# A change to a kernel

A Trainium2 kernel in raw Bass. Each change is traced through the code before it is run; then its result is given, and at the end why.

## The inputs

From the reference program:

~~~python
kernel_name = 'mk_conv_attn_hybrid_d2_conv_nchw256_r2_5fb6e2'
~~~

The reference program's inputs, by name, type and shape:

~~~text
x: float32 [8, 128, 32, 32]
L0_conv_bn_gamma: float32 [128]
L0_conv_bn_beta: float32 [128]
L0_conv_bn_mean: float32 [128]
L0_conv_bn_var: float32 [128]
L0_conv_dw_w: float32 [128]
L0_conv_pw_w: float32 [384, 128]
L0_conv_out_w: float32 [128, 128]
L0_conv_out_b: float32 [128]
L1_attn_w_qkv: float32 [384, 128]
L1_attn_w_proj: float32 [128, 128]
L1_attn_qn_w: float32 [2]
L1_attn_kn_w: float32 [2]
L1_ffn_Wr: float32 [128, 8]
L1_ffn_br: float32 [8]
L1_ffn_W1: float32 [8, 128, 128]
L1_ffn_b1: float32 [8, 128]
L1_ffn_g1: float32 [8, 128]
L1_ffn_be1: float32 [8, 128]
L1_ffn_m1: float32 [8, 128]
L1_ffn_v1: float32 [8, 128]
L1_ffn_W2: float32 [8, 128, 128]
L1_ffn_b2: float32 [8, 128]
L1_ffn_g2: float32 [8, 128]
L1_ffn_be2: float32 [8, 128]
L1_ffn_m2: float32 [8, 128]
L1_ffn_v2: float32 [8, 128]
L1_ffn_Wo: float32 [8, 128, 128]
L1_ffn_bo: float32 [8, 128]
~~~

## The kernel

This version passes the check below. Parts that the changes do not touch are left out, as marked.

~~~python
from contextlib import ExitStack
import concourse.bass as bass
from concourse import mybir
F32 = mybir.dt.float32
BF16 = mybir.dt.bfloat16
I32 = mybir.dt.int32
ACT = mybir.ActivationFunctionType
ALU = mybir.AluOpType
AX_X = mybir.AxisListType.X
ds = bass.ds
P = 128
B = 8
H = W = 32
T = H * W
HALF = T // 2
NT = T // P
NH0 = 4
D0 = P // NH0
NH1 = P // 2
NHB = B * NH1
NE = 8
HG = 4
NG = NHB // HG
BN_EPS0 = 1e-5
LN_EPS = 1e-5
RMS_EPS = 1e-6
BN_EPS = 1e-3
# ... lines 28 to 31 left out
INC = 16
QS = 256
STEPS = T // QS
SUB = 8
TURN = 2 * STEPS * SUB
GK = W
# ... lines 38 to 67 left out
HR = P // HG
# ... lines 69 to 92 left out
VC = HALF // NT
# ... lines 94 to 116 left out
PARAMS = ["L1_ffn_b1", "L1_ffn_g1", "L1_ffn_be1", "L1_ffn_m1", "L1_ffn_v1",
          "L1_ffn_b2", "L1_ffn_g2", "L1_ffn_be2", "L1_ffn_m2", "L1_ffn_v2"]
VECTORS = ["L0_conv_bn_gamma", "L0_conv_bn_beta", "L0_conv_bn_mean", "L0_conv_bn_var",
           "L0_conv_dw_w", "L0_conv_out_b"]
NPR = NE * len(PARAMS) + len(VECTORS)
def hybrid_kernel(nc, a, out):
    x_v = a["x"].rearrange("b c h w -> c b (h w)")
# ... lines 124 to 130 left out
    with ExitStack() as ctx:
        def sb(name, shape, dt=F32):
            return ctx.enter_context(nc.sbuf_tensor(name, shape, dt))
        def sem(name):
            return ctx.enter_context(nc.semaphore(name))
        X = sb("X", [P, B, T])
        WT = sb("WT", [P, 8 * P])
        ident = sb("ident", [P, P])
        mean_w = sb("mean_w", [P, P])
        causal = sb("causal", [P, P])
        PT = sb("PT", [P, NPR])
# ... lines 142 to 150 left out
        class Cut:
            def __init__(self, at=0):
                self.at = at
            def __call__(self, shape, dt=F32):
# ... lines 155 to 165 left out
                names = [f"d{i}" for i in range(len(shape))]
                if len(shape) > 1:
                    ap = ap.rearrange("p (" + " ".join(names) + ") -> p " + " ".join(names),
                                      **dict(zip(names[1:], shape[1:])))
# ... lines 170 to 176 stand in the diff
        parts[0:2] = [cut([6, T], BF16) for _ in range(2)]
        rest0 = [cut([T]) for _ in range(2)]
        cut = Cut()
        E0 = [cut([NT, NH0, QS]) for _ in range(2)]
        K1, K2 = [[cut([NH0, T], BF16) for _ in range(2)] for _ in range(2)]
        Q1, Q2 = [[cut([NH0, HALF], BF16) for _ in range(2)] for _ in range(2)]
        V0 = [cut([T]) for _ in range(2)]
        RS = [cut([NH0, QS], BF16) for _ in range(2)]
        sums = cut([QS])
        rec = cut([QS])
        rec_rest = cut([QS])
        rec_parts = cut([3, QS], BF16)
        maxima = cut([2, NH0, GK], BF16)
        spread = cut([NT, P], BF16)
        window = cut([2 * GK - RB])
        identb = cut([P], BF16)
        cut = Cut()
        V1 = [cut([NT, VW])]
        Qs, Ks = [[cut([T], BF16) for _ in range(2)] for _ in range(2)]
# ... lines 196 to 199 left out
        staged = [cut([HALF]) for _ in range(STAGED)]
# ... lines 201 to 219 left out
        cut = Cut(64 * 1024)
        xc0, sq0 = [cut([T]) for _ in range(2)]
        cut = Cut(80 * 1024)
# ... lines 223 to 225 left out
        cut = Cut(104 * 1024)
# ... lines 227 to 230 left out
        cut = Cut(in_p)
        wB = cut([NE, T])
        h1 = [cut([HALF]) for _ in range(2)]
        cut = Cut(in_h)
        bias_w, wT = [cut([T]) for _ in range(2)]
        cut = Cut()
        h2_first = [cut([HALF]) for _ in range(10)]
        cut = Cut(in_v)
        h2_first += [cut([HALF]) for _ in range(6)]
        cut = Cut(in_pl)
        pieces = [cut([KP, HALF]) for _ in range(PIECES // 2)]
        W2, Wo = [cut([NE, P]) for _ in range(2)]
        cut = Cut()
        pieces += [cut([KP, HALF]) for _ in range(PIECES // 2)]
        cut = Cut(in_c_late)
        h2w = [cut([HALF]) for _ in range(2)]
        res = [cut([HALF]) for _ in range(2)]
# ... lines 248 to 250 left out
        h2 = [cut([HALF]) for _ in range(2)]
        ps = ctx.enter_context(nc.psum_tensor("ps", [P, 8 * HALF], F32))
        def bank(k, n=1):
            return ps[:, k * HALF:(k + n) * HALF]
        c_scale0, c_bias0, c_wq, c_ck, c_t = 0, 1, 2, 4, 6
        c_A1, c_B1, c_A2, c_B2, c_sd = 8, 16, 24, 32, 40
        def cv(c, n=1):
            return CV[:, c:c + n]
        def param(name):
            if name in PARAMS:
                k = NE * PARAMS.index(name)
                return PT[:, k:k + NE]
            k = NE * len(PARAMS) + VECTORS.index(name)
            return PT[:, k:k + 1]
        def wt(what):
            k, n = {"q0": (0, P), "k0": (P, P), "v0": (2 * P, P), "out": (3 * P, P),
# ... lines 267 to 273 stand in the diff
        a_bn, a_mm, a_hi, a_rest, a_lo = [sem(n) for n in ("a_bn", "a_mm", "a_hi", "a_rest", "a_lo")]
        a_stored = [sem(f"a_stored_{k}") for k in range(3)]
        k_loaded = [sem("k_loaded_even"), sem("k_loaded_odd")]
        raw_k_loaded = [sem("raw_k_loaded_even"), sem("raw_k_loaded_odd")]
        raw_q_loaded = [sem("raw_q_loaded_low"), sem("raw_q_loaded_high")]
# ... lines 279 to 281 left out
        b_raw, b_max, b_moved, b_guard = [sem(n) for n in ("b_raw_scores", "b_max", "b_max_turned", "b_guard")]
# ... lines 283 to 303 left out
        f_mm, f_dve, f_exp, f_set = [sem(n) for n in ("f_mm", "f_dve", "f_exp", "f_set")]
        f_gate = sem("f_gate_stored")
        f_wb = [sem(f"f_wb_loaded_{e}") for e in range(NE)]
        f_biased = sem("f_biased")
# ... lines 308 to 317 stand in the diff
        E_LOADS = 4
        MASKS = [sum(j == t for j, t in units) for units in QUADS]
        D_LOADS = 2 * HG
        def wait(eng, s, v):
            if isinstance(v, int) and v <= 0:
                return
            eng.wait_ge(s, v)
        def turns(eng, body, drained):
            for i in range(B // 2):
                body(i, range(TURN))
            for k in range(TAIL + 1):
                body(B // 2, range(k, k + 1))
                drained(k)
        def in_range(i, k, lag):
            if not isinstance(i, int):
# ... lines 333 to 338 stand in the diff
                return
            eng.wait_ge(rs_loaded[st % 2], i * (STEPS * RS_LOADS * INC) + (st // 2 + 1) * (RS_LOADS * INC))
        class Steps:
            def __init__(self, s, names):
                self.s, self.names = s, names
            def after(self, eng, i, name):
                wait(eng, self.s, i * len(self.names) + self.names.index(name) + 1)
# ... lines 346 to 376 left out
        def half(ap, th):
            return ap[:, th * HALF:(th + 1) * HALF]
        def flat(ap):
            return ap.rearrange("p n t -> p (n t)")
        def rows(dram, n, r, k):
            return dram[r:r + k, n, :, :, :].rearrange("r a h t -> (a h) r t")
# ... lines 383 to 399 stand in the diff
                sp.wait_ge(a_lo, b * 2 + 2)
                sp.dma_start(parts0[b].rearrange("k p t -> p k t"), parts[b % 3]).then_inc(a_stored[b % 3], INC)
            def load_k_part(b, par, tile, r, kind, loaded):
                src = parts0[ds(b, 1), kind].rearrange("o (n i) t -> i (o n) t", n=NH0)
                sp.dma_start(tile[par][D0 * r:D0 * (r + 1), :, :], src).then_inc(loaded[par], INC)
            def load_raw_k(b, par):
                for r, tile in enumerate((K1, K2)):
                    load_k_part(b, par, tile, r, 3, raw_k_loaded)
            def load_rest_k(b, par):
                for tile, r, kind in ((K1, 1, 4), (K1, 2, 3), (K2, 0, 5), (K2, 2, 4)):
# ... lines 410 to 413 left out
            def load_q_part(b, th, tile, r, kind, loaded):
                src = parts0[ds(b, 1), kind, :, th * HALF:(th + 1) * HALF].rearrange("o (n i) t -> i (o n) t", n=NH0)
                sp.dma_start(tile[th][D0 * r:D0 * (r + 1), :, :], src).then_inc(loaded[th], INC)
            def load_raw_q(b, th):
                for r in range(2):
                    load_q_part(b, th, Q1, r, 0, raw_q_loaded)
            def load_rest_q(b, th):
                for tile, r, kind in ((Q1, 2, 1), (Q2, 2, 1), (Q2, 1, 2), (Q2, 0, 0)):
                    load_q_part(b, th, tile, r, kind, q_loaded)
            def load_q(b, th):
                load_raw_q(b, th)
# ... lines 425 to 427 left out
            def feed(i, last=False):
                for st in range(2 * STEPS):
                    g = i * (2 * STEPS) + st
                    par, q = st // STEPS, st % STEPS
                    b, sub = i * 2 + par, i * TURN + par * (TURN // 2)
                    if not (last and par == 1) and q == 1:
                        sp.wait_ge(b_qk, sub * 2 + 2 * SUB * (STEPS // 2))
                        load_q(b + 1, 0)
                    for r, part_made in enumerate((b_rhi, b_rmid, b_rlo)):
                        sp.wait_ge(part_made, g + 1)
                        for n in range(NH0):
                            sp.dma_start(RS[st % 2][GK * r:GK * (r + 1), n, :], rec_parts[GK * n:GK * (n + 1), r, :])\
                                .then_inc(rs_loaded[st % 2], INC)
                    if not (last and par == 1) and q == 2:
                        sp.wait_ge(b_qk, sub * 2 + TURN)
                        load_q(b + 1, 1)
                    first_image = isinstance(i, int) and i == 0 and par == 0
                    if q == 0 and not first_image and not (last and par == 1):
                        sp.wait_ge(b_qk, sub * 2)
# ... lines 447 to 462 stand in the diff
            load_k(1, 1)
            for i in range(B // 2):
                feed(i, last=i == B // 2 - 1)
            def store_stacks(n):
                for d in range(2):
                    q, k, r = hi_plane(d), hi_plane(2 + d), 6 * d
                    sp.dma_start(rows(qstack, n, r, 3), planes[:, q:q + 1, :].to_broadcast([P, 3, HALF]))\
                        .then_inc(c_stored, INC)
                    sp.dma_start(rows(qstack, n, r + 3, 2), planes[:, q + 1:q + 2, :].to_broadcast([P, 2, HALF]))\
# ... lines 472 to 503 left out
            for what, first, count in (("hi", 0, 3), ("mid", 3, 2)):
                for d in range(2):
                    C0A.after(sp, 0, f"{what}{d}")
                    plane = hi_plane(d) + (what == "mid")
                    sp.dma_start(rows(qstack, 0, 6 * d + first, count),
                                 planes0[:, plane:plane + 1, :].to_broadcast([P, count, HALF])).then_inc(c_stored, INC)
# ... lines 510 to 557 left out
            for e in range(NE):
                sp.dma_start(wB[:, e, :], gate[e:e + 1, :].to_broadcast([P, T])).then_inc(f_wb[e], INC)
# ... lines 560 to 575 left out
        def _(pool):
            pool.memset(ident[:, :], 0.0).then_inc(ident_set, 1)
# ... lines 578 to 616 left out
            def pool_b(i, only=None):
                for par in range(2) if only is None else [only]:
# ... lines 619 to 622 left out
                    else:
                        wait(pool, rs_loaded[1], i * (RS_LOADS * INC))
# ... lines 625 to 629 left out
            def pool_c0():
                def squares(k):
                    C0A.after(pool, 0, f"s{2 * k + 1}")
                    pool.tensor_tensor(xn0_h[k], xn0_h[k], spare0, ALU.add).then_inc(c0_pool, 1)
# ... lines 634 to 660 left out
            def pool_root(steps, n, p, t_sem, first, v, y, t):
                first()
                for j in (1, 2, 3):
# ... lines 664 to 669 left out
                    pool.tensor_scalar(t, t, -0.5, 1.5, ALU.mult, ALU.add).then_inc(t_sem, 1)
# ... lines 671 to 674 left out
            def pool_c(n):
# ... lines 676 to 681 left out
                for j, last in enumerate(("ssq", "ssk")):
# ... lines 683 to 687 left out
                    pool.tensor_tensor(xn_h[j], xn_h[j], scratch[j], ALU.add).then_inc(c_pool, 1)
# ... lines 689 to 691 left out
                for k, to in enumerate((spare, xn_h[1])):
                    pool.tensor_tensor(to, nrm[k], nrm[2 + k], ALU.mult).then_inc(c_pool, 1)
                CG.after(pool, m, "p1")
                pool.tensor_tensor(spare, spare, xn_h[1], ALU.add).then_inc(c_pool, 1)
# ... lines 696 to 705 left out
                if n + 1 < B:
                    pool_c(n + 1)
                if n:
                    pool_e(n - 1)
# ... lines 710 to 723 stand in the diff
            act.activation(wt("out"), w[:, 3 * P:4 * P], ACT.Copy).then_inc(w_copied, 1)
# ... lines 725 to 732 stand in the diff
                for k in range(2):
                    act.wait_ge(a_mm, b * 3 + k + 1)
                    act.activation(parts[par][:, 3 * k, :], bank(2 * k, 2), ACT.Copy).then_inc(a_hi, 1)
                act.wait_ge(a_mm, b * 3 + 3)
# ... lines 737 to 742 left out
            def act_b(i, subs):
                for k in subs:
                    K = i * TURN + k
                    if k % SUB == L_OUT % SUB and in_range(i, k, L_OUT):
                        g0 = (k - L_OUT) // SUB
                        act.wait_ge(b_pv, i * TURN + (g0 + 1) * SUB)
                        act.activation(Yall[:, ds(i * 2 + g0 // STEPS, 1), (g0 % STEPS) * QS:(g0 % STEPS + 1) * QS]
                                       .rearrange("p o t -> p (o t)"), bank(6)[:, 0:QS], ACT.Copy).then_inc(b_out, 1)
                    if k % NH0 == 0 and in_range(i, k, L_MOVE):
                        c = (k - L_MOVE) % TURN
                        q = c // SUB % STEPS
                        at = (q % 2) * QS + c // NH0 % 2 * P
                        act.wait_ge(b_moved, i * (TURN // NH0) + k // NH0)
# ... lines 756 to 758 left out
                    if k % SUB == 2 and in_range(i, k, L_SUM + SUB):
                        g = i * (2 * STEPS) + (k - L_SUM - SUB) // SUB
                        act.wait_ge(b_sum, g * SUB + SUB)
                        wait(act, b_rec, g)
                        act.activation(sums, bank(7)[:, 0:QS], ACT.Copy).then_inc(b_summed, 1)
                    if k % SUB == 3 and in_range(i, k, L_SUM + SUB + 1):
                        st = (k - L_SUM - SUB - 1) // SUB
                        act.wait_ge(b_rec, i * (2 * STEPS) + st + 1)
# ... lines 767 to 772 left out
                    if in_range(i, k, L_EXP):
# ... lines 774 to 777 left out
                        for hp in range(2):
                            act.wait_ge(b_qk, K * 2 + (hp + 1 - 2 * L_EXP))
                            wait(act, b_pv, K + (1 - L_EXP - 2 * SUB))
                            act.activation(E0[c // SUB % 2][:, c % SUB, 2 * hp:2 * hp + 2, :].rearrange("p n q -> p (n q)"),
                                           bank(2 + hp), ACT.Exp, scale=SCALE0).then_inc(b_exp, 1)
            def act_c0(k):
# ... lines 784 to 800 left out
                elif k == 9:
                    for j in range(2):
                        C0D.after(act, 0, f"v{'qk'[j]}")
                        act.activation(xn0_h[j], xn0_h[j], ACT.Sqrt).then_inc(c0_act, 1)
                    C0P.after(act, 0, "va")
                    act.activation(dev0, variances(bank(2), 0, NT), ACT.Sqrt, bias=eps_c[:, 0:1]).then_inc(c0_act, 1)
                elif k == 12:
                    for j, to in enumerate((spare0, sq0_h[0])):
                        C0D.after(act, 0, f"n{j}")
                        act.activation(to, nrm0[j], ACT.Abs, scale=cv(c_ck + j)).then_inc(c0_act, 1)
# ... lines 811 to 836 left out
            for f in range(NG * NC):
                act.wait_ge(d_qk, f + 1)
                wait(act, d_pv, (BPC * f + BPC - 1 - RING) // HG + 1)
                at = f % PRING * CW
                act.activation(PR1[:, at:at + CW], bank(BPC * (f % 2), BPC), ACT.Exp).then_inc(d_exp, 1)
            def relu1(p, k):
# ... lines 843 to 849 left out
                wait(act, g_h2, n - 1)
                act.activation(h1[k % 2], x, ACT.Relu, bias=cv(c_B1 + e), scale=cv(c_A1 + e)).then_inc(g_r1, 1)
            def relu2(p, k, to):
                n, e = p * (2 * NE) + k, k % NE
                act.wait_ge(g_h2, n + 1)
                act.activation(to, bank(2 + k % 2), ACT.Relu, bias=cv(c_B2 + e), scale=cv(c_A2 + e)).then_inc(g_r2, 1)
# ... lines 856 to 868 left out
                    if n - 1 >= 2 * NE + 2:
                        act.wait_ge(g_w, n - 2)
                    relu2((n - 1) // (2 * NE), k, h2[k % 2])
# ... lines 872 to 883 stand in the diff
                    pe.wait_ge(a_bn, b + 1)
                    for k, w in enumerate(("q0", "k0")):
                        wait(pe, a_rest, b * 2 + (k - 1))
# ... lines 887 to 897 stand in the diff
            pe.wait_ge(a_rest, B * 2)
            pe.wait_ge(b_const, 14)
            def sums_of(i, k, K):
                if in_range(i, k, L_SUM):
                    c = (k - L_SUM) % TURN
                    kb, sl = c % SUB, c // SUB % 2
                    if kb == 0:
                        wait(pe, b_summed, i * (2 * STEPS) + (k - L_SUM) // SUB)
                    pe.wait_ge(b_exp, K * 2 + (2 - 2 * L_SUM))
                    for n in range(NH0):
                        mm = pe.matmul(bank(7)[GK * n:GK * (n + 1), 0:QS],
                                       window[:, GK - RB - RB * kb:2 * GK - RB - RB * kb], E0[sl][:, kb, n, :],
                                       start=kb == 0, stop=kb == SUB - 1, skip_group_check=True)
                    mm.then_inc(b_sum, 1)
            def pe_b(i, subs):
                for k in subs:
                    K = i * TURN + k
                    if k % NH0 == 0 and in_range(i, k, L_MOVE):
                        pe.wait_ge(b_max, K)
                        wait(pe, b_guard, i * (TURN // NH0) + (k // NH0 - 1))
                        wait(pe, b_exp, K * 2 + (-1 - 2 * L_EXP))
                        for n in range(NH0):
# ... lines 920 to 938 stand in the diff
                        if in_range(i, k, L_EXP):
                            c = (k - L_EXP) % TURN
                            par, q, kb = c // (TURN // 2), c // SUB % STEPS, c % SUB
                            at = (q % 2) * QS
                            if k % NH0 == 0 and hp == 0 and in_range(i, k, L_MOVE):
                                wait(pe, b_guard, i * (TURN // NH0) + k // NH0)
                            if kb == 0 and hp == 0:
                                pe.wait_ge(b_guard, (i * (TURN // SUB) + ((k - L_EXP) // SUB + 1)) * (SUB // NH0))
                            if c % (TURN // 2) == 0 and hp == 0:
                                pe.wait_ge(k_loaded[par], ((K - L_EXP) // TURN + 1) * (K_LOADS * INC))
                            if c % (2 * SUB) == 0 and hp == 0:
                                pe.wait_ge(q_loaded[q // 2], ((K - L_EXP) // (TURN // 2) + 1) * (Q_LOADS * INC))
                            wait(pe, b_exp, K * 2 + (hp - 1 - 2 * L_EXP))
                            for n in (2 * hp, 2 * hp + 1):
                                o = bank(2 + hp)[:, (n % 2) * QS:(n % 2 + 1) * QS]
                                pe.matmul(o, K1[par][0:3 * D0, n, kb * P:(kb + 1) * P],
                                          Q1[q // 2][0:3 * D0, n, at:at + QS], start=True, stop=False)
                                mm = pe.matmul(o, K2[par][:, n, kb * P:(kb + 1) * P],
                                               Q2[q // 2][:, n, at:at + QS], start=False, stop=True)
                            mm.then_inc(b_qk, 1)
                        if in_range(i, k, L_NORM):
                            c = (k - L_NORM) % TURN
                            if c % SUB == 0 and hp == 0:
                                wait_moved(pe, i, (k - L_NORM) // SUB)
                            wait(pe, b_norm, K * 2 + (hp - 1 - 2 * L_NORM))
# ... lines 964 to 968 left out
                    if in_range(i, k, L_PV):
                        c = (k - L_PV) % TURN
                        par, kb, sl = c // (TURN // 2), c % SUB, c // SUB % 2
                        if c % (TURN // 2) == 0:
                            wait(pe, v_loaded[par], (i + (k - L_PV) // TURN) * INC)
                        if kb == 0:
                            wait(pe, b_out, i * (2 * STEPS) + (k - L_PV) // SUB)
                        pe.wait_ge(b_norm, K * 2 + (2 - 2 * L_PV))
                        for n in range(NH0):
                            v = kb * P + D0 * n
                            mm = pe.matmul(bank(6)[D0 * n:D0 * (n + 1), 0:QS], V0[par][:, v:v + D0], E0[sl][:, kb, n, :],
                                           start=kb == 0, stop=kb == SUB - 1, skip_group_check=True)
                        mm.then_inc(b_pv, 1)
            def columns(ap, th):
                return ap[:, th * HALF:(th + 1) * HALF]
            def variance(squares, blocks, o, t_sem):
                for t in blocks:
                    mm = pe.matmul(o[:, t * VC:(t + 1) * VC], squares[:, t * P:(t + 1) * P], mean_w[:, 0:VC],
                                   start=True, stop=True)
                mm.then_inc(t_sem, 1)
            def variance_by_head(squares, o, t_sem):
                for th in range(2):
                    mm = pe.matmul(o[NH1 * th:NH1 * (th + 1), :], mean_w[:, 0:NH1], columns(squares, th),
                                   start=True, stop=True)
                mm.then_inc(t_sem, 1)
            def project(n, th, o, t_sem):
                pe.matmul(o, wt("out"), columns(Yall[:, n, :], th), start=True, stop=True).then_inc(t_sem, 1)
            def mean_of(n, th, o, t_sem):
                pe.matmul(o, mean_w[:, :], columns(X[:, n, :], th), start=True, stop=True).then_inc(t_sem, 1)
            def queries_keys(centred, k, o, t_sem):
                for th in range(2):
                    mm = pe.matmul(o[NH1 * th:NH1 * (th + 1), :], wt("qk1")[:, NH1 * k:NH1 * (k + 1)],
                                   columns(centred, th),
                                   start=True, stop=True)
                mm.then_inc(t_sem, 1)
            def values_of(centred, th, o, t_sem):
                for t in range(NT // 2):
                    at = th * HALF + t * P
                    mm = pe.matmul(o[:, t * P:(t + 1) * P], centred[:, at:at + P], wt("v1"), start=True, stop=True)
                mm.then_inc(t_sem, 1)
            def pe_c0(k):
                if k == 1:
                    pe.wait_ge(b_max, SUB * NSTEP)
# ... lines 1012 to 1062 left out
            def pe_e(n, name, o):
# ... lines 1064 to 1079 left out
                elif n + 1 < B:
                    ED.after(pe, n, "Y1")
                    for half_at in range(2):
                        mm = pe.matmul(o[GK * half_at:GK * (half_at + 1), :], Wr[:, :], columns(Yall[:, n, :], half_at),
                                       start=True, stop=True)
                    mm.then_inc(e_pe, 1)
                else:
# ... lines 1087 to 1092 left out
                    for t in range(NT):
                        mm = pe.matmul(o[:, t * NE:(t + 1) * NE], Yall[:, n, t * P:(t + 1) * P], Wr[:, 0:NE],
                                       start=False, stop=t == NT - 1, skip_group_check=True)
                    mm.then_inc(e_pe, 1)
# ... lines 1097 to 1102 left out
            def scores1(f):
# ... lines 1104 to 1107 left out
                wait(pe, d_exp, f - 1)
                at = BPC * (f % 2)
                banks = [(k % BPC, k // HG, k % HG) for k in range(BPC * c, BPC * c + BPC)]
                for r in range(max(len(runs(QUADS[q])) for _, q, _ in banks)):
                    for k, q, h in banks:
                        if r < len(runs(QUADS[q])):
                            s, j, t, n = runs(QUADS[q])[r]
                            mm = pe.matmul(bank(at + k)[:, s * P:(s + n) * P],
                                           Ks[par][HR * h:HR * h + QROWS, j * P:(j + 1) * P],
                                           Qs[par][HR * h:HR * h + QROWS, t * P:(t + n) * P], start=True, stop=True)
                mm.then_inc(d_qk, 1)
# ... lines 1119 to 1133 left out
            def values1(g, q):
# ... lines 1135 to 1139 left out
                if q == 0:
# ... lines 1141 to 1144 left out
                    wait(pe, d_ev, g - 1)
# ... lines 1146 to 1148 left out
                for s, j, t, k in runs(QUADS[q]):
                    high = t >= NT // 2
                    o = bank(6 + g % 2)[:, (t - high * NT // 2) * P:(t + k - high * NT // 2) * P]
                    for h in range(HG):
                        v = VE * (gi * HG + h) + (0 if high else VE // 2)
                        m = min(HR, VW - v) if g < 2 else VE
                        mm = pe.matmul(o[HR * h:HR * h + m, :], V1[n % 2][:, j, v:v + m],
                                       PR1[:, at[h] + s * P:at[h] + (s + k) * P],
                                       start=q == 0, stop=(q, t + k) == (NQ - 1, NT), skip_group_check=True)
                mm.then_inc(d_pv, 1)
            def between(g, slot):
# ... lines 1160 to 1163 left out
                wait(pe, d_ev, g)
# ... lines 1165 to 1198 left out
            def first(p, k):
                wait(pe, g_r1, p * (2 * NE) + k - 1)
                pe.matmul(bank(k % 2), W1[:, k % NE, :], half(Yall[:, ORDER[p], :], k // NE), start=True, stop=True)\
                    .then_inc(g_h1, 1)
            def second(p, k):
                n = p * (2 * NE) + k
                pe.wait_ge(g_r1, n + 1)
                wait(pe, g_r2, n - 1)
# ... lines 1207 to 1213 left out
            for name in TAIL_ORDER:
# ... lines 1215 to 1220 left out
                elif name == "tr":
                    pe.wait_ge(f_dve, 6)
                    for t in range(NT):
                        mm = pe.transpose(bank(6, 2)[0:NE, t * P:(t + 1) * P], lw[:, t, :], ident[:, :])
                    mm.then_inc(f_mm, 1)
                elif name == "bias":
                    pe.wait_ge(f_dve, 7)
                    for th in range(2):
                        mm = pe.matmul(bank(4 + th), bo[:, :], wT[0:NE, th * HALF:(th + 1) * HALF], start=True, stop=True)
                    mm.then_inc(f_mm, 1)
# ... lines 1231 to 1250 left out
                second(B - 1, k - 1)
                third(B - 1, k - 2)
            second(B - 1, 2 * NE - 1)
            third(B - 1, 2 * NE - 2)
# ... lines 1255 to 1308 stand in the diff
                            e = E0[c // SUB % 2][:, c % SUB, 2 * hp:2 * hp + 2, :].rearrange("p n q -> p (n q)")
                            dve.wait_ge(b_spread, K * 2 + (hp + 1 - 2 * L_NORM))
                            dve.tensor_tensor(e, e, bank(4 + hp), ALU.mult).then_inc(b_norm, 1)
                    if k % SUB == 2 and in_range(i, k, L_SUM + SUB):
                        g = i * (2 * STEPS) + (k - L_SUM - SUB) // SUB
                        dve.wait_ge(b_summed, g + 1)
                        wait(dve, b_rrest, g)
                        dve.reciprocal(rec, sums).then_inc(b_rec, 1)
                    if k % SUB == 3 and in_range(i, k, L_SUM + SUB + 1):
                        g = i * (2 * STEPS) + (k - L_SUM - SUB - 1) // SUB
                        dve.wait_ge(b_rhi, g + 1)
                        wait(dve, b_rlo, g)
# ... lines 1321 to 1323 left out
            def residual(n, th, o, t_sem):
                x = columns(X[:, n, :], th)
                dve.scalar_tensor_tensor(x, o, param("L0_conv_out_b"), x, ALU.add, ALU.add).then_inc(t_sem, 1)
            def dve_c0(k):
# ... lines 1328 to 1331 left out
                elif k == 3:
                    for th in range(2):
                        C0P.after(dve, 0, f"m{th}")
                        dve.tensor_tensor(xc0_h[th], columns(X[:, 0, :], th), bank(th), ALU.subtract).then_inc(c0_dve, 1)
                elif k == 6:
                    C0P.after(dve, 0, "vb")
                    dve.tensor_scalar(nrm0[4], bank(0), LN_EPS, RMS_EPS, ALU.add, ALU.mult).then_inc(c0_dve, 1)
                elif k == 9:
                    C0D.after(dve, 0, "eb")
                    for j in range(2):
                        C0G.after(dve, 0, f"ss{j}")
                        dve.scalar_tensor_tensor(xn0_h[j], xn0_h[j], 0.5, nrm0[4], ALU.mult, ALU.add).then_inc(c0_dve, 1)
                elif k == 11:
                    for j in range(2):
                        C0A.after(dve, 0, f"rsd{j}")
                        dve.reciprocal(xn0_h[j], xn0_h[j]).then_inc(c0_dve, 1)
# ... lines 1348 to 1355 left out
                elif k == 13:
                    C0D.after(dve, 0, "p1")
                    dve.tensor_tensor(xn0_h[0], xn0_h[0], xn0_h[1], ALU.add).then_inc(c0_dve, 1)
                    C0A.after(dve, 0, "ab1")
                    dve.tensor_tensor(spare0, spare0, sq0_h[0], ALU.add).then_inc(c0_dve, 1)
                    C0D.after(dve, 0, "bound")
                    dve.scalar_tensor_tensor(nrm0[4], xn0_h[0], GUARD, spare0, ALU.add, ALU.min).then_inc(c0_dve, 1)
# ... lines 1363 to 1368 left out
                elif k == 15:
                    C0A.after(dve, 0, "sd")
                    dve.reciprocal(dev0, dev0).then_inc(c0_dve, 1)
# ... lines 1372 to 1376 left out
            def root_first(steps, n, name, t_sem, v, y):
                steps.after(dve, n, name)
                dve.tensor_scalar(y.bitcast(I32), v.bitcast(I32), -0.5, MAGIC, ALU.mult, ALU.add).then_inc(t_sem, 1)
            def root_round(steps, n, p, j, t_sem, v, y, t):
# ... lines 1381 to 1385 left out
                dve.scalar_tensor_tensor(y, t, 1.5, y, ALU.add, ALU.mult).then_inc(t_sem, 1)
# ... lines 1387 to 1389 left out
            def dve_c(n, name, o):
                m = n - 1
                CP.after(dve, m, name)
                if name in ("m0", "m1"):
# ... lines 1394 to 1396 left out
                    dve.tensor_tensor(xc_h[th], columns(X[:, n, :], th), o, ALU.subtract).then_inc(c_dve, 1)
                elif name in ("q0", "q1", "k0", "k1"):
                    dve.tensor_copy(nrm[("q0", "q1", "k0", "k1").index(name)], o).then_inc(c_dve, 1)
                elif name == "vb":
                    dve.tensor_scalar(nrm[4], o, LN_EPS, RMS_EPS, ALU.add, ALU.mult).then_inc(c_dve, 1)
# ... lines 1402 to 1415 left out
            def dve_c_window(n, gi):
# ... lines 1417 to 1422 left out
                def begun(j):
# ... lines 1424 to 1426 left out
                    dve.scalar_tensor_tensor(xn_h[j], xn_h[j], 0.5, nrm[4], ALU.mult, ALU.add).then_inc(c_dve, 1)
# ... lines 1428 to 1442 left out
                elif gi == 8:
# ... lines 1444 to 1448 left out
                    dve.tensor_scalar(xn_h[0], xn_h[0], cv(c_ck), None, ALU.mult).then_inc(c_dve, 1)
                    CD.after(dve, m, "ab")
                    dve.scalar_tensor_tensor(xn_h[0], xn_h[1], cv(c_ck + 1), xn_h[0], ALU.mult, ALU.add).then_inc(c_dve, 1)
# ... lines 1452 to 1458 left out
                elif gi == 10:
                    CG.after(dve, m, "own")
                    dve.scalar_tensor_tensor(nrm[4], spare, GUARD, xn_h[0], ALU.add, ALU.min).then_inc(c_dve, 1)
# ... lines 1462 to 1473 left out
            def dve_e(n, use_name, o):
# ... lines 1475 to 1480 left out
                elif name in ("x0", "x1"):
                    x = columns(X[:, n, :], th)
                    dve.tensor_tensor(x, x, o, ALU.add).then_inc(e_dve, 1)
# ... lines 1484 to 1653 left out
~~~

## The check

Each version is built for the chip and then run in the instruction-level simulator with its race detector on. The run must end, and the outputs must be finite and agree with the reference within bounds. A version can fail by a data race, a semaphore race, a deadlock, NaN or inf, wrong values, a read of memory that it has not written, or a refusal by the build. The simulator fills memory that was never written with NaN and refuses most reads of bytes that still belong to an earlier tile.

## Change 1, to the kernel above

~~~diff
--- before.py
+++ after.py
@@ -170,7 +170,7 @@
                 return ap
         cut = Cut()
         WR = cut([8, P])
-        PRr = cut([P])
+        PRr, PRv = [cut([P]) for _ in range(2)]
         xbn = [cut([T]) for _ in range(2)]
         parts = [None, None, cut([6, T], BF16)]
         cut = Cut(NT * NH0 * QS * 4)
@@ -267,7 +267,8 @@
                     "qk1": (4 * P, 2 * P), "v1": (6 * P, P), "proj": (7 * P, P)}[what]
             return WT[:, k:k + n]
         w_loaded, ffn_w_loaded = sem("w_loaded"), sem("ffn_w_loaded")
-        x_loaded_first, x_loaded_rest = sem("x_loaded_first"), sem("x_loaded_rest")
+        x_loaded = [sem(f"x_loaded_{k}") for k in range(3)]
+        vectors_loaded, params_loaded, rows_loaded = [sem(n) for n in ("vectors_loaded", "params_loaded", "rows_loaded")]
         ident_set, eps_set = sem("ident_set"), sem("eps_set")
         w_turned, w_copied = sem("w_turned"), sem("w_copied")
         param_step, param_sd = sem("param_step"), sem("param_sd")
@@ -308,10 +309,11 @@
         g_h1, g_r1, g_h2, g_r2 = [sem(n) for n in ("g_h1", "g_relu1", "g_h2", "g_relu2")]
         g_w, g_y3, g_res = [sem(n) for n in ("g_weighted", "g_third", "g_res")]
         out_stored = [sem("out_stored_low"), sem("out_stored_high")]
-        W_LOADS = 4 + len(PARAMS) + len(VECTORS) + 3
+        NFP = NE * len(PARAMS)
         FFN_LOADS = 4
         K_LOADS, Q_LOADS, RAW_LOADS = 4, 4, 2
         RAMP = 12
+        AHEAD = 8
         RS_LOADS = 3 * NH0
         NSTEP = B * STEPS
         C_STORES = 13
@@ -333,6 +335,8 @@
                 return True
             return 0 <= i * TURN + k - lag < B // 2 * TURN
         def raw_bank(K):
+            if K < AHEAD:
+                return 6
             return 4 * (K % 2) if K < RAMP else 0
         def wait_moved(eng, i, st):
             if isinstance(i, int) and i * 2 * STEPS + st < 0:
@@ -383,17 +387,18 @@
         block = ctx.enter_context(nc.Block())
         @block.sync
         def _(sp):
-            sp.dma_start(X[:, 0:2, :], x_v[:, 0:2, :]).then_inc(x_loaded_first, INC)
+            sp.dma_start(X[:, 0, :], x_v[:, 0, :]).then_inc(x_loaded[0], INC)
             sp.dma_start(WR[:, 0:3, :], a["L0_conv_pw_w"].rearrange("(k p) c -> p k c", p=P)).then_inc(w_loaded, INC)
             sp.dma_start(WR[:, 3, :], a["L0_conv_out_w"]).then_inc(w_loaded, INC)
             sp.dma_start(WR[:, 4:7, :], a["L1_attn_w_qkv"].rearrange("(k p) c -> p k c", p=P)).then_inc(w_loaded, INC)
             sp.dma_start(WR[:, 7, :], a["L1_attn_w_proj"]).then_inc(w_loaded, INC)
+            sp.dma_start(X[:, 1, :], x_v[:, 1, :]).then_inc(x_loaded[1], INC)
+            sp.dma_start(X[:, 2:B, :], x_v[:, 2:B, :]).then_inc(x_loaded[2], INC)
             for k, name in enumerate(["L1_attn_qn_w", "L1_attn_kn_w"]):
                 sp.dma_start(qkw[:, 2 * k:2 * k + 2],
-                             a[name].rearrange("(o c) -> o c", o=1).to_broadcast([P, 2])).then_inc(w_loaded, INC)
+                             a[name].rearrange("(o c) -> o c", o=1).to_broadcast([P, 2])).then_inc(rows_loaded, INC)
             sp.dma_start(br_b[:, :],
-                         a["L1_ffn_br"].rearrange("(o c) -> o c", o=1).to_broadcast([P, NE])).then_inc(w_loaded, INC)
-            sp.dma_start(X[:, 2:B, :], x_v[:, 2:B, :]).then_inc(x_loaded_rest, INC)
+                         a["L1_ffn_br"].rearrange("(o c) -> o c", o=1).to_broadcast([P, NE])).then_inc(rows_loaded, INC)
             sp.dma_start(Wr[:, 0:NE], a["L1_ffn_Wr"]).then_inc(ffn_w_loaded, INC)
             sp.dma_start(bo[:, :], a["L1_ffn_bo"]).then_inc(ffn_w_loaded, INC)
             def store_parts(b):
@@ -447,16 +452,18 @@
                         load_k(b + 1, 1 - par)
                         sp.wait_ge(b_pv, sub)
                         load_v(b + 1, 1 - par)
-            for b in range(5):
+            for b in range(2):
                 store_parts(b)
             sp.wait_ge(a_stored[0], INC)
             load_raw_k(0, 0)
-            for th in range(2):
-                load_raw_q(0, th)
+            load_raw_q(0, 0)
+            for b in range(2, 6):
+                store_parts(b)
+            load_raw_q(0, 1)
             load_rest_k(0, 0)
             for th in range(2):
                 load_rest_q(0, th)
-            for b in range(5, B):
+            for b in range(6, B):
                 store_parts(b)
             for k in range(3):
                 sp.wait_ge(a_stored[k], len(range(k, B, 3)) * INC)
@@ -710,14 +717,15 @@
             pool_e(B - 1)
         @block.scalar
         def _(act):
+            for k, name in enumerate(VECTORS):
+                act.dma_start(PRv[k:k + 1, :], a[name].rearrange("(o c) -> o c", o=1)).then_inc(vectors_loaded, INC)
             for k, name in enumerate(PARAMS):
-                act.dma_start(PRr[NE * k:NE * (k + 1), :], a[name]).then_inc(w_loaded, INC)
-            for k, name in enumerate(VECTORS):
-                r = NE * len(PARAMS) + k
-                act.dma_start(PRr[r:r + 1, :], a[name].rearrange("(o c) -> o c", o=1)).then_inc(w_loaded, INC)
+                act.dma_start(PRr[NE * k:NE * (k + 1), :], a[name]).then_inc(params_loaded, INC)
             act.wait_ge(eps_set, 4)
             act.activation(eps_c[:, 4:5], eps_c[:, 2:3], ACT.Sqrt)
-            act.wait_ge(w_turned, 1)
+            act.wait_ge(param_step, 2)
+            act.activation(cv(c_sd + 2 * NE), cv(c_sd + 2 * NE), ACT.Sqrt).then_inc(param_sd, 1)
+            act.wait_ge(w_turned, 2)
             w = bank(0, 2)
             act.activation(WT[:, 0:3 * P].rearrange("p (s n i) -> p n s i", s=3, n=NH0),
                            w[:, 0:3 * P].rearrange("p (n s i) -> p n s i", s=3, n=NH0), ACT.Copy).then_inc(w_copied, 1)
@@ -725,8 +733,8 @@
             act.activation(wt("qk1").rearrange("p (s d h) -> p s h d", s=2, d=2),
                            w[:, 4 * P:6 * P].rearrange("p (s h d) -> p s h d", s=2, d=2), ACT.Copy).then_inc(w_copied, 1)
             act.activation(WT[:, 6 * P:8 * P], w[:, 6 * P:8 * P], ACT.Copy).then_inc(w_copied, 1)
-            act.wait_ge(param_step, 3)
-            act.activation(cv(c_sd, 17), cv(c_sd, 17), ACT.Sqrt).then_inc(param_sd, 1)
+            act.wait_ge(param_step, 10)
+            act.activation(cv(c_sd, 2 * NE), cv(c_sd, 2 * NE), ACT.Sqrt).then_inc(param_sd, 1)
             for b in range(B):
                 par = b % 3
                 wait(act, a_stored[par], b // 3 * INC)
@@ -872,12 +880,30 @@
         @block.tensor
         def _(pe):
             pe.wait_ge(ident_set, 4)
-            pe.wait_ge(w_loaded, W_LOADS * INC)
+            pe.wait_ge(vectors_loaded, len(VECTORS) * INC)
+            pe.transpose(bank(7)[:, 0:len(VECTORS)], PRv[0:len(VECTORS), :], ident[0:len(VECTORS), 0:len(VECTORS)])\
+                .then_inc(w_turned, 1)
+            pe.wait_ge(w_loaded, 4 * INC)
             for k in range(8):
                 mm = pe.transpose(ps[:, k * P:(k + 1) * P], WR[:, k, :], ident[:, :])
             mm.then_inc(w_turned, 1)
-            pe.transpose(bank(2)[:, 0:NPR], PRr[0:NPR, :], ident[0:NPR, 0:NPR]).then_inc(w_turned, 1)
+            pe.wait_ge(params_loaded, len(PARAMS) * INC)
+            pe.transpose(bank(6)[:, 0:NFP], PRr[0:NFP, :], ident[0:NFP, 0:NFP]).then_inc(w_turned, 1)
             pe.wait_ge(w_copied, 4)
+            def raw(i, k):
+                K = i * TURN + k
+                par, q, qb = k // (TURN // 2), k // SUB % STEPS, k // NH0 % 2
+                n, th = k % NH0 // 2 * 2, k % 2
+                if k % (TURN // 2) == 0:
+                    pe.wait_ge(raw_k_loaded[par], i * (RAW_LOADS * INC) + RAW_LOADS * INC)
+                if q % 2 == 0 and k % SUB == 0:
+                    pe.wait_ge(raw_q_loaded[q // 2], (i * 2 + (par + 1)) * (RAW_LOADS * INC))
+                wait(pe, b_max, K - 1 if AHEAD <= K < RAMP else K)
+                at = (q % 2) * QS + qb * P
+                for r, keys in enumerate((K1, K2)):
+                    mm = pe.matmul(bank(raw_bank(K) + r), Q1[q // 2][D0 * r:D0 * (r + 1), n + r, at:at + P],
+                                   half(keys[par][D0 * r:D0 * (r + 1), n + r, :], th), start=True, stop=True)
+                mm.then_inc(b_raw, 1)
             def pe_a(i):
                 for par in range(2):
                     b = i * 2 + par
@@ -887,11 +913,15 @@
                         for th in range(2):
                             mm = pe.matmul(bank(2 * k + th), wt(w), half(xbn[par], th), start=True, stop=True)
                         mm.then_inc(a_mm, 1)
+                        if 3 * b + k >= 3 * B - AHEAD:
+                            raw(0, 3 * b + k - (3 * B - AHEAD))
                     wait(pe, a_hi, b * 5 - 2)
                     for t in range(NT):
                         mm = pe.matmul(bank(4, 2)[:, t * P:(t + 1) * P], xbn[par][:, t * P:(t + 1) * P], wt("v0"),
                                        start=True, stop=True)
                     mm.then_inc(a_mm, 1)
+                    if 3 * b + 2 >= 3 * B - AHEAD:
+                        raw(0, 3 * b + 2 - (3 * B - AHEAD))
             for i in range(B // 2):
                 pe_a(i)
             pe.wait_ge(a_hi, B * 5 - 2)
@@ -920,19 +950,8 @@
                             mm = pe.matmul(bank(2)[3 * GK:P, n * P:(n + 1) * P],
                                            maxima[:, (k - L_MOVE) // NH0 % 2, n, :], identb, start=True, stop=True)
                         mm.then_inc(b_moved, 1)
-                    if in_range(i, k, 0):
-                        par, q, qb = k // (TURN // 2), k // SUB % STEPS, k // NH0 % 2
-                        n, th = k % NH0 // 2 * 2, k % 2
-                        if k % (TURN // 2) == 0:
-                            pe.wait_ge(raw_k_loaded[par], i * (RAW_LOADS * INC) + RAW_LOADS * INC)
-                        if q % 2 == 0 and k % SUB == 0:
-                            pe.wait_ge(raw_q_loaded[q // 2], (i * 2 + (par + 1)) * (RAW_LOADS * INC))
-                        wait(pe, b_max, K - 1 if K < RAMP else K)
-                        at = (q % 2) * QS + qb * P
-                        for r, keys in enumerate((K1, K2)):
-                            mm = pe.matmul(bank(raw_bank(K) + r), Q1[q // 2][D0 * r:D0 * (r + 1), n + r, at:at + P],
-                                           half(keys[par][D0 * r:D0 * (r + 1), n + r, :], th), start=True, stop=True)
-                        mm.then_inc(b_raw, 1)
+                    if in_range(i, k, 0) and not (i == 0 and k < AHEAD):
+                        raw(i, k)
                     if k % NH0 == 0:
                         sums_of(i, k, K)
                     for hp in range(2):
@@ -1255,54 +1274,65 @@
             third(B - 1, 2 * NE - 1)
         @block.vector
         def _(dve):
-            dve.wait_ge(w_turned, 2)
-            dve.tensor_copy(PT[:, :], bank(2)[:, 0:NPR]).then_inc(param_step, 1)
-            dve.wait_ge(param_step, 1)
-            dve.tensor_scalar(cv(c_sd, NE), param("L1_ffn_v1"), BN_EPS, None, ALU.add).then_inc(param_step, 1)
-            dve.tensor_scalar(cv(c_sd + NE, NE), param("L1_ffn_v2"), BN_EPS, None, ALU.add)
-            dve.tensor_scalar(cv(c_sd + 2 * NE), param("L0_conv_bn_var"), BN_EPS0, None, ALU.add)\
-                .then_inc(param_step, 1)
-            step = [3]
+            step = [0]
             def chain(ins):
                 step[0] += 1
                 ins.then_inc(param_step, 1)
                 dve.wait_ge(param_step, step[0])
+            dve.wait_ge(w_turned, 1)
+            chain(dve.tensor_copy(PT[:, NFP:NPR], bank(7)[:, 0:len(VECTORS)]))
+            chain(dve.tensor_scalar(cv(c_sd + 2 * NE), param("L0_conv_bn_var"), BN_EPS0, None, ALU.add))
             dve.wait_ge(param_sd, 1)
-            dve.wait_ge(param_step, 3)
-            chain(dve.reciprocal(cv(c_sd, 17), cv(c_sd, 17)))
+            chain(dve.reciprocal(cv(c_sd + 2 * NE), cv(c_sd + 2 * NE)))
             chain(dve.tensor_tensor(cv(c_scale0), param("L0_conv_bn_gamma"), cv(c_sd + 2 * NE), ALU.mult))
             chain(dve.tensor_tensor(cv(c_scale0), cv(c_scale0), param("L0_conv_dw_w"), ALU.mult))
             chain(dve.tensor_tensor(cv(c_bias0), param("L0_conv_bn_beta"), param("L0_conv_dw_w"), ALU.mult))
             chain(dve.tensor_tensor(cv(c_t), param("L0_conv_bn_mean"), cv(c_scale0), ALU.mult))
             chain(dve.tensor_tensor(cv(c_bias0), cv(c_bias0), cv(c_t), ALU.subtract))
+            def raw_maxima(i, k):
+                K = i * TURN + k
+                dve.wait_ge(b_raw, K + 1)
+                wait(dve, b_moved, i * (TURN // NH0) + (k // NH0 - 1))
+                n, y = k % NH0 // 2 * 2, k % 2 * (H // 2)
+                dve.reduce_max(maxima[:, k // NH0 % 2, n:n + 2, y:y + H // 2],
+                               bank(raw_bank(K), 2).rearrange("p (n y x) -> p n y x", n=2, x=GK), AX_X).then_inc(b_max, 1)
             def normalized(b):
                 wait(dve, a_mm, b * 3 - 3)
                 dve.tensor_scalar(xbn[b % 2], X[:, b, :], cv(c_scale0), cv(c_bias0),
                                   ALU.mult, ALU.add).then_inc(a_bn, 1)
-            dve.wait_ge(x_loaded_first, INC)
+            dve.wait_ge(x_loaded[0], INC)
             normalized(0)
+            dve.wait_ge(w_turned, 3)
+            chain(dve.tensor_copy(PT[:, 0:NFP], bank(6)[:, 0:NFP]))
+            dve.tensor_scalar(cv(c_sd, NE), param("L1_ffn_v1"), BN_EPS, None, ALU.add)
+            chain(dve.tensor_scalar(cv(c_sd + NE, NE), param("L1_ffn_v2"), BN_EPS, None, ALU.add))
             for b in range(B):
-                if b + 1 == 2:
-                    dve.wait_ge(x_loaded_rest, INC)
+                if b + 1 in (1, 2):
+                    dve.wait_ge(x_loaded[b + 1], INC)
+                ahead = 3 * b - (3 * B - AHEAD)
+                if ahead >= 1:
+                    raw_maxima(0, ahead - 1)
                 if b + 1 < B:
                     normalized(b + 1)
                 for k in range(2):
+                    if ahead + k >= 0:
+                        raw_maxima(0, ahead + k)
                     dve.wait_ge(a_hi, b * 5 + (k + 1))
                     wait(dve, a_lo, b * 2 + (k - 1))
                     dve.tensor_tensor(rest0[k], bank(2 * k, 2), parts[b % 3][:, 3 * k, :],
                                       ALU.subtract).then_inc(a_rest, 1)
+            raw_maxima(0, AHEAD - 1)
+            dve.wait_ge(param_sd, 2)
+            chain(dve.reciprocal(cv(c_sd, 2 * NE), cv(c_sd, 2 * NE)))
+            dve.wait_ge(rows_loaded, 3 * INC)
             chain(dve.tensor_scalar(cv(c_wq, 2), qkw[:, 0:2], SCALE1, None, ALU.mult))
             chain(dve.scalar_tensor_tensor(cv(c_ck, 2), qkw[:, 2:4], -1.0, qkw[:, 2:4], ALU.mult, ALU.max))
             chain(dve.tensor_scalar(cv(c_ck, 2), cv(c_ck, 2), 2.0 ** 0.5, None, ALU.mult))
             def dve_b(i, subs):
                 for k in subs:
                     K = i * TURN + k
-                    if in_range(i, k, 0):
-                        dve.wait_ge(b_raw, K + 1)
-                        wait(dve, b_moved, i * (TURN // NH0) + (k // NH0 - 1))
-                        n, y = k % NH0 // 2 * 2, k % 2 * (H // 2)
-                        dve.reduce_max(maxima[:, k // NH0 % 2, n:n + 2, y:y + H // 2],
-                                       bank(raw_bank(K), 2).rearrange("p (n y x) -> p n y x", n=2, x=GK), AX_X).then_inc(b_max, 1)
+                    if in_range(i, k, 0) and not (i == 0 and k < AHEAD):
+                        raw_maxima(i, k)
                     if in_range(i, k, L_NORM):
                         c = (k - L_NORM) % TURN
                         for hp in range(2):
~~~

### Trace

**Step 1, the diff by hunk.**
- `PRv` (512 B) is added after `PRr`; `xbn` and `parts[2]` shift.
- `x_loaded_first/rest` become `x_loaded[0..2]`; `vectors_loaded`, `params_loaded`, `rows_loaded` are new.
- `W_LOADS` goes; `NFP` = 80 and `AHEAD` = 8 arrive.
- `raw_bank(K)` gives banks 6, 7 for K < 8.
- SP: X is loaded in three parts; `qkw` and `br_b` count on `rows_loaded`.
- SP: raw K and raw Q low move ahead of stores 2 to 4.
- ACT: vector rows go to `PRv`; the Sqrt splits into columns 56 and 40..55 of CV.
- PE: vectors transpose to bank 7 and FFN rows to bank 6; `raw` is a function called from `pe_a`.
- `pe_b` and `dve_b` skip K < 8; the DVE prologue is reordered and `raw_maxima` runs inside the phase A loop.

**Step 2, space.** The first cut holds `WR` 4096 + `PRr` 512 + `PRv` 512 + `xbn` 8192 + `parts[2]` 12288 = 25600 bytes, below the next cut at 32768. There `parts[0:2]` take 24576 and `rest0` 8192, ending at 65536. `E0` takes 2 × 32768, so `K1` starts at 65536. `maxima` lies past 128 KiB. The early K, Q and maxima writes therefore touch none of the printed phase A cuts.

**Step 3, vectors.** Six ACT DMAs fill `PRv[0:6]`; PE waits `vectors_loaded >= 96`. The transpose gives [128, 6] in bank 7, and DVE copies it to `PT[:, 80:86]`, six columns since `NPR` = 86. `param` indexes vectors from 80, so the names match. The weights go to banks 0, 1 after `w_loaded >= 64`, four loads. Ten FFN DMAs fill rows 0..79; `params_loaded >= 160` matches. The three `w_turned` increments come in the order vectors, weights, FFN. ACT waits 2 and DVE waits 1 then 3, which agrees.

**Step 4, does the parameter handshake lock?** DVE: copy = 1, var add = 2. ACT waits 2, takes the root of column 56, and gives `param_sd` 1. DVE chains reciprocal 3, scale 4 and 5, bias 6, t 7, bias 8. After `normalized(0)` the FFN copy is 9; the v1 add carries no increment; the v2 add is 10. ACT waits 10, after its weight copies. PE's third transpose precedes its `w_copied` wait, so DVE's wait on 3 does not depend on ACT's weight copies. No cycle.

Is the v1 add covered by step 10? It precedes v2 on DVE, whose queue the Trainium skill (PSUM page) calls strict FIFO. The VectorE page says that its per-op DRAIN does not protect a same-engine read of fresh data, but v2 does not read v1's output. ACT reads only after v2 completes.

**Step 5, X.** Image 0 waits `x_loaded[0]`. In the loop, b = 0 waits `x_loaded[1]` before `normalized(1)` and b = 1 waits `x_loaded[2]` before `normalized(2)`. Each semaphore has one DMA. `rows_loaded >= 48` matches two `qkw` loads plus `br_b`, and DVE waits on it before reading `qkw`. The reader of `br_b` is in lines left out.

**Step 6, which raw calls run early?** 3B − AHEAD = 16. b = 5: k = 1 gives raw 0, V gives raw 1. b = 6: raws 2, 3, 4. b = 7: raws 5, 6, 7. That is eight calls, and `pe_b` skips exactly k < 8 at i = 0. All have q = 0, so only `Q1[0]` and the low half-load are needed.

DVE: b = 5, ahead = −1, maxima 0 at k = 1. b = 6, ahead = 2: maxima 1, then 2 and 3. b = 7, ahead = 5: maxima 4, then 5 and 6. After the loop: 7. Eight in order.

**Step 7, can PE and DVE block each other?**
- b = 5: PE's k = 1 needs `a_rest >= 10`, complete after b = 4. Raw 0 has no `b_max` wait. DVE has made `a_rest` 11 and then takes maxima 0. V needs `a_hi >= 23`, from image 4. Raw 1 needs `b_max >= 1`.
- b = 6: DVE takes maxima 1 (raw 1 is issued at the end of b = 5), then `normalized(7)` on `a_mm >= 18`, already issued. PE's k = 0 needs `a_bn >= 7` and `a_rest >= 11`; raw 2 needs `b_max >= 2`. PE's k = 1 needs `a_rest >= 12`, and raw 3 needs `b_max >= 3`, given at DVE k = 0.
- b = 7: PE needs `a_rest` 13 then 14, both made in b = 6. Raw 7 needs `b_max >= 7`, made at DVE k = 1 before its a_hi wait.

No cycle appears.

**Step 8, does SP supply the raw loads in time?** SP stores 0 and 1, waits `a_stored[0] >= 16`, then loads raw K and Q low. Store 3 is not yet issued, so only store 0 can satisfy the 16. The loads need nothing of image 2 or later. ACT at image 5 needs store 2, image 6 store 3 and image 7 store 4; these follow the loads and need only `a_lo`. Store 5 waits `a_lo >= 12`, which ACT lets Pool reach, since PE's raw 0 waits only on loads already issued.

**Step 9, banks 6 and 7.** DVE's FFN copy from bank 6 and vector copy from bank 7 both precede `normalized(1)`; PE reaches raw 0 only after `a_bn >= 6`. Phase A matmuls use banks 0 to 5. Raw r = 0 goes to bank 6 and r = 1 to bank 7, so the two row tiles never share a bank. Each raw K waits `b_max >= K` below 8, so DVE has finished reading.

At K = 8 the wait is 7 and the bank is 0. K = 9 uses bank 4 with wait 8; K = 10 uses bank 0 with wait 9; K = 11 bank 4 with wait 10; K = 12 bank 0 with wait 12. Banks 0 to 3 are free by `pe.wait_ge(a_rest, B * 2)`; 4 and 5 by `a_hi >= 38`, the same count progression as the `b * 5 - 2` V wait. Bank 7 sums wait on `b_exp`, which follows the guard of a full step of eight maxima.

**Step 10, maxima slots.** K 0..3 fill slot 0 and 4..7 slot 1, with b_moved waits of −1 and 0, both skipped. K = 8 reuses slot 0 after `b_moved >= 1`. The move waits `b_max >= K`. Raw no longer sits behind `b_const >= 14`; it reads only `Q1`, `K1`, `K2` rows that the raw loads write, and the constants' printed readers keep the wait.

**Step 11, shifted totals.** In the printed lines `param_step` now ends at 14 where it ended at 12, and `param_sd` at 2. Any fixed wait on these, or on `w_loaded`, in lines left out is not visible. `parts[2]` under `E0[0]` keeps its reader; store 5 is issued earlier than before.

**Step 12, weighing.** No printed line yields a fault. The riskiest new access is raw 0..7 writing banks 6, 7 during phase A; `wait(pe, b_max, ...)` with `a_bn >= 6` closes it. The forecast is a pass, with residual risk in unseen waits.

Verdict before the run: it passes the check (chance of passing: 83 in 100).

### Result

The version passed the check. It also gave the right result on a Trainium2 chip.

## Why change 1 passed

A near version deadlocked:

~~~text
DeadlockException: Deadlock detected!
simulate(): machine quiescent with 66 timeline(s) still parked — deadlock:
  core 0 I-11294: parked on SemWait { wait: SyncWait { sync_type: semaphore, id: 117, ant_name: Some("a_rest"), wait_mode: sem_ge_imm, wait_value: Some(1), wait_reg: None }, receive_overhead_ns: 29 }
  core 0 I-3062: parked on SemWait { wait: SyncWait { sync_type: semaphore, id: 116, ant_name: Some("a_hi"), wait_mode: sem_ge_imm, wait_value: Some(4), wait_reg: None }, receive_overhead_ns: 35 }
[cut]
~~~

From that version to this one:

~~~diff
--- before.py
+++ after.py
@@ -734,5 +734,5 @@
                            w[:, 4 * P:6 * P].rearrange("p (s h d) -> p s h d", s=2, d=2), ACT.Copy).then_inc(w_copied, 1)
             act.activation(WT[:, 6 * P:8 * P], w[:, 6 * P:8 * P], ACT.Copy).then_inc(w_copied, 1)
-            act.wait_ge(param_step, 11)
+            act.wait_ge(param_step, 10)
             act.activation(cv(c_sd, 2 * NE), cv(c_sd, 2 * NE), ACT.Sqrt).then_inc(param_sd, 1)
             for b in range(B):
~~~

The easiest place to break is the handshake on `param_step` between DVE and ACT, now run twice. DVE's increments count as follows: vector copy 1, variance add 2, reciprocal 3, two scale steps 4 and 5, bias product 6, `c_t` 7, bias difference 8, FFN copy 9, and the chained `L1_ffn_v2` add 10. The `L1_ffn_v1` add carries no increment. The eleventh is the reciprocal of `cv(c_sd, 2 * NE)`, behind `dve.wait_ge(param_sd, 2)`, and ACT gives that second `param_sd` only after its own wait.

`act.wait_ge(param_step, 10)` is therefore the highest count ACT can ask for. The near version asked for 11, so ACT and DVE would wait on each other. ACT then never enters its image loop and gives no `a_hi`. DVE stops earlier, at its first `a_hi` wait, and gives no `a_rest`.

The message fits: `a_rest` at 1 is likely PE's `wait(pe, a_rest, b * 2 + (k - 1))` at b = 1, k = 0. The waiter on `a_hi` at 4 is not in a printed line, and the lines shown do not include ACT's own wait. The deciding rule comes from the code: a wait may ask only for increments that can be issued without its own engine's later work.

The trace in hindsight. Step 4 decided it: it counts DVE to 8, then FFN copy 9 and `L1_ffn_v2` add 10, and matches ACT's wait. It did not say that increment 11 sits behind `param_sd` 2, though step 11's totals of 14 and 2 are right for the printed lines. Recounting also confirms step 6 (eight raw calls from index 16) and step 7's waits. The pass settles, for the simulator, the doubt in step 11 over unseen fixed waits. Step 8's claim that ACT lets `a_lo` reach 12 rested partly on left-out lines, as did step 5 on the reader of `br_b`.

To carry over. When a shared step counter is split or reordered between two engines, recount every increment, skipping instructions that carry none, and check that the awaited one is not behind a wait that only the waiter's own later work can satisfy.
